# A change to a kernel

A Trainium2 kernel in raw Bass. Each change is traced through the code before it is run; then its result is given, and at the end why.

## The reference

~~~python
import numpy as np
import jax
import jax.numpy as jnp
def _softmax(x, axis=-1):
    return jax.nn.softmax(x, axis=axis)
def _gelu(x):
    return jax.nn.gelu(x, approximate=True)
def _silu(x):
    return jax.nn.silu(x)
def _sigmoid(x):
    return jax.nn.sigmoid(x)
def _layernorm(x, axis=-1, eps=1e-05):
    m = jnp.mean(x, axis=axis, keepdims=True)
    v = jnp.var(x, axis=axis, keepdims=True)
    return (x - m) / jnp.sqrt(v + eps)
def _scatter_add(tgt, idx, src, axis=0):
    return tgt.at[idx].add(src)
def _segment_sum(src, seg, n):
    return jax.ops.segment_sum(src, seg, n)
kernel_name = 'mk_rec_standalone_d1_rec_r8_303928'
def setup_inputs(seed: int=0):
    np.random.seed(seed)
    _w = jnp.asarray
    def _rec_inputs():
        import jax
        import jax.numpy as jnp
        _rk = jax.random.key(seed)
        r_inputs = -0.000154849 + 1.00019 * jax.random.normal(jax.random.fold_in(_rk, 1), (512, 40, 64), jnp.float32)
        return r_inputs
    r_inputs = _rec_inputs()
    def _L0_rec_setup():
        import jax, jax.numpy as jnp
        import numpy as np
        FIELD_NUM = 40
        EMBED_DIM = 64
        BATCH = 256
        _I, _J = np.triu_indices(FIELD_NUM, k=1)
        PAIR_I = jnp.asarray(_I)
        PAIR_J = jnp.asarray(_J)
        key = jax.random.key(seed)
        k1, k2 = jax.random.split(key)
        inputs = jax.random.normal(k1, (BATCH, FIELD_NUM, EMBED_DIM), dtype=jnp.float32)
        w = jax.random.normal(k2, (EMBED_DIM, EMBED_DIM), dtype=jnp.float32) * (1.0 / EMBED_DIM) ** 0.5
        return {'inputs': inputs, 'w': w}
    _L0_rec_all = _L0_rec_setup()
    _L0_rec_in = {k: v for k, v in _L0_rec_all.items() if k in ('w',)}
    del _L0_rec_all
    return {'r_inputs': r_inputs, 'L0_rec_w': _L0_rec_in['w']}
def reference(r_inputs, L0_rec_w):
    import jax
    import jax.numpy as jnp
    def _L0_rec_ref(inputs, w):
        import jax, jax.numpy as jnp
        import numpy as np
        FIELD_NUM = 40
        EMBED_DIM = 64
        BATCH = 256
        _I, _J = np.triu_indices(FIELD_NUM, k=1)
        PAIR_I = jnp.asarray(_I)
        PAIR_J = jnp.asarray(_J)
        xw = jnp.einsum('bfd,de->bfe', inputs, w)
        p = xw[:, PAIR_I, :] * inputs[:, PAIR_J, :]
        B = inputs.shape[0]
        return p.reshape(B, -1)
    y = _L0_rec_ref(r_inputs, L0_rec_w)
    return y
_drawn_inputs = setup_inputs
def setup_inputs(seed=0):
    import zlib
    import numpy as np
    out = dict(_drawn_inputs(seed))
    spreads = {}
    factors = {}
    for name, (base, spread) in spreads.items():
        noise = np.random.default_rng([zlib.crc32(name.encode()), seed]).standard_normal(out[name].shape)
        drawn = base * np.exp(spread * noise) if base else spread * noise
        out[name] = jnp.asarray(drawn.astype(out[name].dtype))
    for name, factor in factors.items():
        out[name] = (out[name] * factor).astype(out[name].dtype)
    return out
~~~

## The kernel

This version passes the check below.

~~~python
from contextlib import ExitStack
import concourse.bass as bass
from concourse import mybir
F32 = mybir.dt.float32
ALU = mybir.AluOpType
P = 128
BANK = 512
PAIR = 2
GROUP = 8
EARLY_PART = 4
DMA_DONE = 16
LAST_FIELDS = 20
LINE = 256
CHUNK_FIELDS = [2, 2, 3, 4, 5, 7, 16, 4, 5, 7, 11, 15, 5, 7, 11, 15, 5, 7, 8, 17]
RING_PAIRS = 640
TURNS = 4
def rec_pair_products(nc: bass.Bass, x: bass.AP, w: bass.AP, out: bass.AP):
    batch, fields, dim = x.shape
    tiles = batch // P
    groups = fields // GROUP
    row = fields * dim
    assert batch == tiles * P and fields == groups * GROUP and PAIR * dim == P
    def pair_start(i):
        return i * (fields - 1) - i * (i - 1) // 2
    fields_in_order = [(t, i, t * pair_start(fields - 1) + pair_start(i)) for t in range(tiles) for i in range(fields - 1)]
    assert sum(CHUNK_FIELDS) == len(fields_in_order)
    chunk_firsts = [sum(CHUNK_FIELDS[:c]) for c in range(len(CHUNK_FIELDS))]
    chunks = [fields_in_order[first:first + count] for first, count in zip(chunk_firsts, CHUNK_FIELDS)]
    chunk_start = [chunk[0][2] for chunk in chunks] + [tiles * pair_start(fields - 1)]
    chunk_pairs = [end - start for start, end in zip(chunk_start, chunk_start[1:])]
    ring_start = [0]
    for pairs, following in zip(chunk_pairs, chunk_pairs[1:]):
        end = ring_start[-1] + pairs
        ring_start.append(end if end + following <= RING_PAIRS else 0)
    displaced = [max((e for e in range(c) if ring_start[e] < ring_start[c] + chunk_pairs[c]
                      and ring_start[c] < ring_start[e] + chunk_pairs[e]), default=None) for c in range(len(chunks))]
    assert all(e is None or c - e <= TURNS for c, e in enumerate(displaced))
    group_last_chunk = [max(c for c, chunk in enumerate(chunks) for t, i, _ in chunk if t * groups + i // GROUP == n)
                        for n in range(tiles * groups)]
    later_groups = [(t, g) for t in range(tiles) for g in range(groups)][1:]
    x_rows = x.rearrange("(p t) f d -> p (t f d)", t=tiles)
    out_rows = out.rearrange("(p t) c -> p (t c)", t=tiles)
    early = GROUP * dim
    most = tiles * row - LAST_FIELDS * dim
    with ExitStack() as ctx:
        def sbuf(name, shape):
            return ctx.enter_context(nc.sbuf_tensor(name, shape, F32, align_bytes=LINE))
        def psum(name, shape):
            return ctx.enter_context(nc.psum_tensor(name, shape, F32))
        def sem(name):
            return ctx.enter_context(nc.semaphore(name))
        ident = sbuf("ident", [P, P])
        w_twice = sbuf("w_twice", [P, dim])
        x_sb = sbuf("x_sb", [P, tiles * row])
        xw_sb = sbuf("xw_sb", [P, row])
        xT_sb = sbuf("xT_sb", [P, 2, GROUP // PAIR, P])
        xwT_sb = sbuf("xwT_sb", [P, 2, GROUP // PAIR, P])
        products = sbuf("products", [P, RING_PAIRS * dim])
        xT_ps = [psum(f"xT_ps{n}", [P, GROUP // PAIR, P]) for n in range(2)]
        xwT_ps = [psum(f"xwT_ps{n}", [P, GROUP // PAIR, P]) for n in range(2)]
        xw_ps = [psum(f"xw_ps{n}", [P, GROUP // PAIR, P]) for n in range(2)]
        first_ps = psum("first_ps", [P, PAIR, BANK])
        ident_zeroed = sem("ident_zeroed")
        ident_ready = sem("ident_ready")
        w_landed = [sem("w_landed0"), sem("w_landed1")]
        x_first_early_landed = sem("x_first_early_landed")
        x_first_late_landed = sem("x_first_late_landed")
        x_second_landed = sem("x_second_landed")
        x_most_landed = sem("x_most_landed")
        x_last_landed = sem("x_last_landed")
        first_turned = sem("first_turned")
        first_turned_copied = sem("first_turned_copied")
        first_projected = sem("first_projected")
        first_ready = sem("first_ready")
        turned = sem("turned")
        turned_copied = sem("turned_copied")
        projected = sem("projected")
        projected_copied = sem("projected_copied")
        turned_back = sem("turned_back")
        xw_ready = sem("xw_ready")
        chunk_ready = sem("chunk_ready")
        stored = [sem(f"stored{n}") for n in range(TURNS)]
        def sync_program(sp):
            sp.dma_start(x_sb[:, 0:early], x_rows[:, 0:early]).then_inc(x_first_early_landed, DMA_DONE)
            sp.dma_start(x_sb[:, early:row], x_rows[:, early:row]).then_inc(x_first_late_landed, DMA_DONE)
            sp.dma_start(x_sb[:, row:2 * row], x_rows[:, row:2 * row]).then_inc(x_second_landed, DMA_DONE)
            sp.dma_start(x_sb[:, 2 * row:most], x_rows[:, 2 * row:most]).then_inc(x_most_landed, DMA_DONE)
            sp.dma_start(x_sb[:, most:tiles * row], x_rows[:, most:tiles * row]).then_inc(x_last_landed, DMA_DONE)
            sp.wait_ge(x_most_landed, DMA_DONE)
            for c, pairs in enumerate(chunk_pairs):
                sp.wait_ge(chunk_ready, c + 1)
                sp.dma_start(out_rows[:, chunk_start[c] * dim:chunk_start[c + 1] * dim],
                             products[:, ring_start[c] * dim:(ring_start[c] + pairs) * dim]).then_inc(stored[c % TURNS], DMA_DONE)
            for n in range(TURNS):
                sp.wait_ge(stored[n], DMA_DONE * len(chunks[n::TURNS]))
        def gpsimd_program(pool):
            nc.gpsimd.memset(ident[:, :], 0.0).then_inc(ident_zeroed, 1)
            pool.wait_ge(ident_zeroed, 1)
            nc.gpsimd.affine_select(out=ident[:, :], in_=ident[:, :], compare_op=ALU.not_equal, fill=1.0, base=0,
                                    pattern=[[-1, P]], channel_multiplier=1).then_inc(ident_ready, 1)
        def tensor_program(pe):
            def turn_first_part(part):
                for k in range(EARLY_PART // PAIR):
                    at = (part * EARLY_PART + k * PAIR) * dim
                    last = nc.tensor.transpose(xT_ps[part][:, k, :], x_sb[:, at:at + P], ident[:, :])
                last.then_inc(first_turned, 1)
            def project_first_side(part, side):
                d_rows = slice(side * dim, (side + 1) * dim)
                for pair in range(EARLY_PART // PAIR):
                    last = nc.tensor.matmul(first_ps[:, side, pair * dim:(pair + 1) * dim],
                                            xT_sb[d_rows, part, pair, :], w_twice[d_rows, :], start=True, stop=True)
                last.then_inc(first_projected, 1)
            def first_group():
                turn_first_part(0)
                turn_first_part(1)
                pe.wait_ge(first_turned_copied, 1)
                for side, landed in enumerate(w_landed):
                    pe.wait_ge(landed, DMA_DONE)
                    project_first_side(0, side)
                pe.wait_ge(first_turned_copied, 2)
                for side in range(PAIR):
                    pe.wait_ge(first_ready, side + 1)
                    project_first_side(1, side)
            def turn(n):
                t, g = later_groups[n]
                for k in range(GROUP // PAIR):
                    at = t * row + (g * GROUP + k * PAIR) * dim
                    last = nc.tensor.transpose(xT_ps[n % 2][:, k, :], x_sb[:, at:at + P], ident[:, :])
                last.then_inc(turned, 1)
            def project(n):
                pe.wait_ge(turned_copied, n + 1)
                for side in range(PAIR):
                    d_rows = slice(side * dim, (side + 1) * dim)
                    last = nc.tensor.matmul(xwT_ps[n % 2][d_rows, :, :], w_twice[d_rows, :], xT_sb[d_rows, n % 2, :, :],
                                            start=True, stop=True)
                last.then_inc(projected, 1)
            def turn_back(n):
                pe.wait_ge(projected_copied, n + 1)
                for k in range(GROUP // PAIR):
                    last = nc.tensor.transpose(xw_ps[n % 2][:, k, :], xwT_sb[:, n % 2, k, :], ident[:, :])
                last.then_inc(turned_back, 1)
            def x_of_group(n):
                if n == 0:
                    pe.wait_ge(x_first_late_landed, DMA_DONE)
                elif later_groups[n] == (1, 0):
                    pe.wait_ge(x_second_landed, DMA_DONE)
                elif later_groups[n] == (2, 0):
                    pe.wait_ge(x_most_landed, DMA_DONE)
                    pe.wait_ge(x_last_landed, DMA_DONE)
            pe.wait_ge(ident_ready, 1)
            pe.wait_ge(x_first_early_landed, DMA_DONE)
            first_group()
            x_of_group(0)
            turn(0)
            for n in range(len(later_groups)):
                if n + 1 < len(later_groups):
                    x_of_group(n + 1)
                    turn(n + 1)
                project(n)
                if n > 0:
                    turn_back(n - 1)
            turn_back(len(later_groups) - 1)
        def scalar_program(act):
            def copy_first_turned(part):
                act.wait_ge(first_turned, part + 1)
                nc.scalar.copy(xT_sb[:, part, 0:EARLY_PART // PAIR, :],
                               xT_ps[part][:, 0:EARLY_PART // PAIR, :]).then_inc(first_turned_copied, 1)
            def copy_first_projected(part, side):
                act.wait_ge(first_projected, part * PAIR + side + 1)
                nc.scalar.copy(
                    xw_sb[:, part * EARLY_PART * dim:(part + 1) * EARLY_PART * dim].rearrange(
                        "p (pair side e) -> p side pair e", side=PAIR, e=dim)[:, side, :, :],
                    first_ps[:, side, 0:EARLY_PART // PAIR * dim].rearrange("p (pair e) -> p pair e", e=dim)
                ).then_inc(first_ready, 1)
            def copy_turned(n):
                act.wait_ge(turned, n + 1)
                nc.scalar.copy(xT_sb[:, n % 2, :, :], xT_ps[n % 2][:, :, :]).then_inc(turned_copied, 1)
            def copy_projected(n):
                act.wait_ge(projected, n + 1)
                nc.scalar.copy(xwT_sb[:, n % 2, :, :], xwT_ps[n % 2][:, :, :]).then_inc(projected_copied, 1)
            def copy_back(n):
                t, g = later_groups[n]
                act.wait_ge(turned_back, n + 1)
                if t > 0:
                    act.wait_ge(chunk_ready, group_last_chunk[(t - 1) * groups + g] + 1)
                nc.scalar.copy(xw_sb[:, g * GROUP * dim:(g + 1) * GROUP * dim].rearrange("p (k c) -> p k c", c=P),
                               xw_ps[n % 2][:, :, :]).then_inc(xw_ready, 1)
            for h, landed in enumerate(w_landed):
                act.dma_start(w_twice[h * dim:(h + 1) * dim, :], w).then_inc(landed, DMA_DONE)
            copy_first_turned(0)
            copy_first_turned(1)
            for part in range(GROUP // EARLY_PART):
                for side in range(PAIR):
                    copy_first_projected(part, side)
            copy_turned(0)
            for n in range(len(later_groups)):
                if n + 1 < len(later_groups):
                    copy_turned(n + 1)
                copy_projected(n)
                if n > 0:
                    copy_back(n - 1)
            copy_back(len(later_groups) - 1)
        def vector_program(dve):
            dve.wait_ge(x_first_early_landed, DMA_DONE)
            dve.wait_ge(x_first_late_landed, DMA_DONE)
            for c, chunk in enumerate(chunks):
                if displaced[c] is not None:
                    dve.wait_ge(stored[displaced[c] % TURNS], DMA_DONE * (displaced[c] // TURNS + 1))
                for t, i, start in chunk:
                    if t == 0 and i < PAIR:
                        dve.wait_ge(first_ready, i + 1)
                    elif t == 0 and i == EARLY_PART:
                        dve.wait_ge(first_ready, PAIR * PAIR)
                    elif (t > 0 or i > 0) and i % GROUP == 0:
                        dve.wait_ge(xw_ready, t * groups + i // GROUP)
                    later = fields - 1 - i
                    at = (ring_start[c] + start - chunk_start[c]) * dim
                    x_at = t * row + (i + 1) * dim
                    last = nc.vector.tensor_tensor(
                        products[:, at:at + later * dim].rearrange("p (j e) -> p j e", e=dim),
                        xw_sb[:, i * dim:(i + 1) * dim].unsqueeze(1).to_broadcast([P, later, dim]),
                        x_sb[:, x_at:x_at + later * dim].rearrange("p (j e) -> p j e", e=dim), ALU.mult)
                last.then_inc(chunk_ready, 1)
        sync_program(nc.sync)
        gpsimd_program(nc.gpsimd)
        tensor_program(nc.tensor)
        scalar_program(nc.scalar)
        vector_program(nc.vector)
def kernel(r_inputs, L0_rec_w):
    import numpy as np
    import concourse.bacc as bacc
    from concourse.bass_utils import run_bass_kernel_spmd
    batch, fields, dim = r_inputs.shape
    arrays = {
        "x_dram": np.ascontiguousarray(r_inputs),
        "w_dram": np.ascontiguousarray(L0_rec_w),
    }
    nc = bacc.Bacc("TRN2", target_bir_lowering=False, num_devices=1, dynamic_dma_scratch_size=1024)
    ins = [nc.dram_tensor(name, a.shape, F32, kind="ExternalInput").ap() for name, a in arrays.items()]
    out_shape = (batch, fields * (fields - 1) // 2 * dim)
    out = nc.dram_tensor("out_dram", out_shape, F32, kind="ExternalOutput").ap()
    rec_pair_products(nc, *ins, out)
    return run_bass_kernel_spmd(nc, [arrays], core_ids=[0]).results[0]["out_dram"]
~~~

## The check

Each version is built for the chip and then run in the instruction-level simulator with its race detector on. The run must end, and the outputs must be finite and agree with the reference within bounds. A version can fail by a data race, a semaphore race, a deadlock, NaN or inf, wrong values, a read of memory that it has not written, or a refusal by the build. The simulator fills memory that was never written with NaN and refuses most reads of bytes that still belong to an earlier tile.

## Change 1, to the kernel above

~~~diff
--- before.py
+++ after.py
@@ -10,6 +10,7 @@
 EARLY_PART = 4
 DMA_DONE = 16
 LAST_FIELDS = 20
+GATE_PARTS = 12
 LINE = 256
 CHUNK_FIELDS = [2, 2, 3, 4, 5, 7, 16, 4, 5, 7, 11, 15, 5, 7, 11, 15, 5, 7, 8, 17]
 RING_PAIRS = 640
@@ -86,7 +87,7 @@
             sp.dma_start(x_sb[:, row:2 * row], x_rows[:, row:2 * row]).then_inc(x_second_landed, DMA_DONE)
             sp.dma_start(x_sb[:, 2 * row:most], x_rows[:, 2 * row:most]).then_inc(x_most_landed, DMA_DONE)
             sp.dma_start(x_sb[:, most:tiles * row], x_rows[:, most:tiles * row]).then_inc(x_last_landed, DMA_DONE)
-            sp.wait_ge(x_most_landed, DMA_DONE)
+            sp.wait_ge(x_most_landed, GATE_PARTS)
             for c, pairs in enumerate(chunk_pairs):
                 sp.wait_ge(chunk_ready, c + 1)
                 sp.dma_start(out_rows[:, chunk_start[c] * dim:chunk_start[c + 1] * dim],
~~~

### Trace

1. The diff has two hunks. The first adds the constant `GATE_PARTS = 12`. The second changes one wait on the sync queue, from `sp.wait_ge(x_most_landed, DMA_DONE)` to `sp.wait_ge(x_most_landed, GATE_PARTS)`, that is from 16 to 12. No buffer, bank, shape, index or increment changes. `GATE_PARTS` has no other use.

2. Who increments the semaphore? Only `sp.dma_start(x_sb[:, 2 * row:most], ...).then_inc(x_most_landed, DMA_DONE)` does, once, so its value runs from 0 to 16. With row = 40·64 = 2560 and tiles = 4, the load covers columns 5120 to 10240 − 1280 = 8960 on 128 partitions. The waiters are the sync queue (now at 12) and `x_of_group`, where the tensor queue still waits for 16.

3. What does 12 mean? The Trainium skill's page on DMA says that a completion of 16 counts up to 16 engines that finish independently, and that an intermediate value does not tell which bytes have landed. After the new wait up to a quarter of the load may be missing. Any later access on the sync queue that needs those bytes would race, unless another wait orders it after the whole load.

4. What does the sync queue do after the wait? Each trip waits `sp.wait_ge(chunk_ready, c + 1)` and then reads `products[...]` and writes `out_rows[...]`. It touches neither `x_sb` nor `x_rows`. For c = 0 the chunk is fields 0 and 1 of t = 0, 39 + 38 = 77 pairs: the store reads products columns 0 to 77·64 = 4928 after `chunk_ready` reaches 1. That increment hangs on the chunk's last `tensor_tensor`, and vector instructions are strict FIFO with completion-attached updates. The products bytes are therefore ordered without the gate.

5. Did the gate carry order for the vector engine's reads of `x_sb`? The vector program waits for neither `x_second_landed` nor `x_most_landed`. Its first read of t = 2 is at field index 78. The counts 2, 2, 3, 4, 5, 7, 16 sum to 39 and 4, 5, 7, 11, 15 sum to 81, so the twelfth chunk (c = 11) holds fields 66 to 80 and contains it. There `(t > 0 or i > 0) and i % GROUP == 0` gives `xw_ready >= 2*5 + 0` = 10. The tenth increment is from `copy_back(9)`, and `later_groups[9]` is (2, 0).

6. Does that path reach the loads? `copy_back(9)` waits on `turned_back` 10, which follows `projected_copied`, `projected`, `turned_copied` and `turn(9)`. Before `turn(9)`, `x_of_group(9)` waits `x_most_landed` 16 and `x_last_landed` 16. So t = 2 and t = 3 reads follow complete loads through a chain that never passes the sync queue. For t = 1, group (1, 0) waits on `x_second_landed` likewise.

7. Do ring slots or output writes depend on the gate? A chunk that reuses slots waits on `stored[displaced[c] % TURNS]` for `DMA_DONE * (displaced[c] // TURNS + 1)`, at the full multiple of 16. Issuing the early stores sooner changes no such count. Each chunk writes its own output columns. The last trip, c = 19, and the drain are unchanged: 20 chunks over 4 semaphores give 5 increments each, and each final wait is for 80.

8. Can the earlier store issue create overlap on `stored[n]`? Chunk c and chunk c + 4 share one semaphore. Chunk 4 is issued only after `chunk_ready` 5; whether chunk 0's store has landed by then rests on the displaced waits, and these depended on vector progress before as well. The old gate lay ahead of chunk 0's store, not between chunks 0 and 4, so it never ordered that pair. The change adds no such hazard.

9. Can the wait hang? The count reaches 16, above 12, with no clear in the code, so `wait_ge` is met. The wait is a legal integer compare, and only increments carry a multiple-of-16 rule.

10. Is the wait itself a semaphore race? Only one DMA increments this semaphore, so no second DMA can supply the 12. Yet inside that DMA any 12 of the 16 engine increments can meet it; if the detector models those as separate increments, a wait on a partial count may be reported. The Trainium skill does not say how a simulator counts them. A detector that sees one increment of 16 sees one source only.

11. Forecast: no data, value or progress depends on the partial gate. The riskiest thing is the wait on 12 itself, closed by the sole incrementing `dma_start` and by `chunk_ready` guarding every store. The remaining doubt is a report on the partial count, so a pass is modestly favoured.

Verdict before the run: it passes the check (chance of passing: 57 in 100).

### Result

The version failed with a semaphore race.

~~~text
SemaphoreRace: SP (I-55) waits for semaphore $107 x_most_landed >= 12, which can be met part-way through SP (I-52) (incremented it to 16): on hardware the wait may pass before all of it has landed.
~~~

## Trying a fix

Step 10 already named this fault: SP (I-55) is the sync queue's gate for GATE_PARTS, 12, of `x_most_landed`; SP (I-52) is the one load that raises it to 16. A repair must give the early three quarters a load and semaphore of their own, waited for at the full 16.

~~~diff
--- before.py
+++ after.py
@@ -44,4 +44,5 @@
     early = GROUP * dim
     most = tiles * row - LAST_FIELDS * dim
+    gate = 2 * row + (most - 2 * row) * GATE_PARTS // DMA_DONE
     with ExitStack() as ctx:
         def sbuf(name, shape):
@@ -68,4 +69,5 @@
         x_first_late_landed = sem("x_first_late_landed")
         x_second_landed = sem("x_second_landed")
+        x_gate_landed = sem("x_gate_landed")
         x_most_landed = sem("x_most_landed")
         x_last_landed = sem("x_last_landed")
@@ -86,7 +88,8 @@
             sp.dma_start(x_sb[:, early:row], x_rows[:, early:row]).then_inc(x_first_late_landed, DMA_DONE)
             sp.dma_start(x_sb[:, row:2 * row], x_rows[:, row:2 * row]).then_inc(x_second_landed, DMA_DONE)
-            sp.dma_start(x_sb[:, 2 * row:most], x_rows[:, 2 * row:most]).then_inc(x_most_landed, DMA_DONE)
+            sp.dma_start(x_sb[:, 2 * row:gate], x_rows[:, 2 * row:gate]).then_inc(x_gate_landed, DMA_DONE)
+            sp.dma_start(x_sb[:, gate:most], x_rows[:, gate:most]).then_inc(x_most_landed, DMA_DONE)
             sp.dma_start(x_sb[:, most:tiles * row], x_rows[:, most:tiles * row]).then_inc(x_last_landed, DMA_DONE)
-            sp.wait_ge(x_most_landed, GATE_PARTS)
+            sp.wait_ge(x_gate_landed, DMA_DONE)
             for c, pairs in enumerate(chunk_pairs):
                 sp.wait_ge(chunk_ready, c + 1)
@@ -147,4 +150,5 @@
                     pe.wait_ge(x_second_landed, DMA_DONE)
                 elif later_groups[n] == (2, 0):
+                    pe.wait_ge(x_gate_landed, DMA_DONE)
                     pe.wait_ge(x_most_landed, DMA_DONE)
                     pe.wait_ge(x_last_landed, DMA_DONE)
~~~

The gate now waits for all 16 of a load of its own, columns 5120 to 8000; 2880 is 12/16 of 3840. The rest, 8000 to 8960, keeps `x_most_landed`. The new risk is a reader that misses one half: the tensor queue waits for both before `turn(9)`, and vector reads of t = 2 and 3 follow through `xw_ready`. One more semaphore is a small risk, so a pass is likely. Chance of passing: 95 in 100.

The patched version passed the check.

The run confirms that a full wait on the gate's own load removes the report and shows no other fault; the patched version was not run on a chip. The patch cures the fault and keeps a gate that does not wait for the last 960 columns of the old load, at the cost of one more load and semaphore. "A repair must give" is too strong: by the code `chunk_ready` guards every store, so dropping the gate would also serve (not run). Nor did the count of 12 name "the early three quarters" of the columns: the engines share that load by partitions. "One half" is 2880 or 960 columns.

## Why change 1 failed

Only a DMA's full count means landed data, by the Trainium skill's DMA page; one producer does not make a partial threshold sound. Before the change the threshold equalled the whole increment. On a chip the early pass is real, but by the printed code no wrong byte would follow: the sync queue then only stores `products`, and the tensor queue waits in full. So only the checker objects here (not run on a chip).

The trace in hindsight. The forecast went wrong in steps 10 and 11. Step 10 reached the right place, "any 12 of the 16 engine increments can meet it", then left open how a simulator counts them, and step 11 closed it with "the sole incrementing `dma_start`". That assumed that a race needs two instructions or a harmed reader. The stated check already fails a version for a semaphore race, and the DMA page, cited in step 3, describes up to 16 engines that finish independently. Threshold 12 against `DMA_DONE = 16` was enough to forecast the report.

Step 9 is false where it says that "only increments carry a multiple-of-16 rule": the same page's rules for kernel authors also say to wait for multiples of 16. Its point that the wait cannot hang is true.

Step 3's "up to a quarter of the load may be missing" holds for this load: 128 partitions on both sides give k = 16, so nothing is posted in advance and at most four engines' shares are outstanding at 12. Which shares those are, the count does not tell.

The data tracing in steps 4, 6 and 7 holds. Step 5's conclusion holds too, apart from a slip: 4, 5, 7, 11, 15 sum to 42, and 81 is the running total with the 39 before them.

Step 8 is false where it says that the landing of chunk 0's store before chunk 4's is issued "rests on the displaced waits". The 504 pairs of chunks 0 to 4 fit in the ring of 640, so `displaced` is None for all five and no such wait comes before chunk 4. Both stores may be in flight on `stored[0]`; the first wait on it, before chunk 7, is for 32 and counts both in full. Its conclusion that the change adds no hazard there holds.

To carry over. For a wait on a DMA's semaphore, check that the threshold falls where a whole increment ends, here a multiple of 16; a value inside one DMA's increment, where the wait can be met part-way through that DMA, is a semaphore race in this check even with a single producer and no dependent reader. A multiple of 16 is not enough by itself where another DMA in flight can fill the same count.
